# A change to a kernel

A Trainium2 kernel in raw Bass. Each change is traced through the code before it is run; then its result is given, and at the end why.

## The inputs

The reference program's inputs, by name, type and shape:

~~~text
x: float32 [64, 128, 512]
ctx_2048: float32 [64, 128, 512]
mask_BxS2_bk0: bool [64, 128]
L0_ffn_G: float32 [512, 8]
L0_ffn_gate_w: float32 [8, 64, 512]
L0_ffn_up_w: float32 [8, 64, 512]
L0_ffn_down_w: float32 [8, 512, 64]
L0_ffn_lora_A: float32 [8, 16, 512]
L0_ffn_lora_B: float32 [8, 512, 16]
~~~

## The kernel

This version passes the check below. Parts that the changes do not touch are left out, as marked.

~~~python
from contextlib import ExitStack
import numpy as np
import concourse.bass as bass
from concourse import mybir
F32 = mybir.dt.float32
F32R = mybir.dt.float32r
BF16 = mybir.dt.bfloat16
I32 = mybir.dt.int32
U32 = mybir.dt.uint32
U8 = mybir.dt.uint8
ALU = mybir.AluOpType
ACT = mybir.ActivationFunctionType
AX = mybir.AxisListType
B, S, D = 64, 128, 512
P = 128
KD = D // P
E, FE, R = 8, 64, 16
TOK = B * S
EPS = 1e-5
BIG = 1e30
SCALE = 1.0 / np.sqrt(float(D))
TB = 4
NB = B // TB
EP = E - 1
REGION = TOK + 2 * P
PADS = [REGION * e + P for e in range(EP)]
FIRST = [at + P for at in PADS]
NOWHERE = EP * REGION
ROWS = NOWHERE + P
XW, SHIFT, RSTD, W1, ROW1, W2, ROW2, TOKEN = 520, 512, 513, 514, 515, 516, 517, 518
ZW = D + XW
NQ = TOK // P + EP - 1
GU = 2 * FE + R
WE = KD * GU
Q = FE // 2
KG = 3 * Q
assert 2 * R == Q
BA = 11
KA = TB * BA - (EP - 1)
COVER = TB * BA + 2 * EP
KEPT = 64
GB, EB = 4, 3
assert E <= 1 << EB
GROUPS = [range(at, min(at + GB, hi)) for lo, hi in ((0, KA), (KA, NQ)) for at in range(lo, hi, GB)]
EARLY_GROUPS = -(-KA // GB)
assert COVER <= NQ
GP = 32
SEG = 3 * E
SWEEP = B + 2
WARM = 44, 12
SUMS_AT = sorted([*range(TB * 2 + 3, B, TB), TB * 5 + 1, TB * 9 + 1])
assert len(SUMS_AT) == 2 * E
ADDED_AT = [t + 1 if t % TB == TB - 1 else t for t in SUMS_AT]
TICKS = 2 * NQ + 3
TALLY, EARLY_TABLE = TB * BA + 4, TB * BA + 10
RANKED, SHARED, PACE, TABLE, SKIP = 1, 5, 3, 27, 34
RX, RC, RE = 11, 6, 16
assert RC % 2 == 0
CG, CT = D, D + E
CW = CT + KD * (S + E)
RO, RS = 9, 12
RI = RO + RS
IDENT, BEFORE, BASE, ROW0, LAST0, IOTA, NEXT, PART, SIGN, LOW, IDS, STRIPS, PACK = np.cumsum(
    [0, P, P, 2 * E, 2 * E, 2 * E, E, SEG, 1, 1, 1, TB, 2 * E]).tolist()
NCONST = PACK + len(GROUPS)
def xattn_moe(nc, x, cc, mask, wg, dn, g, consts, out):
    with ExitStack() as stack:
        def sb_of(held, name, shape, dt=F32):
            return held.enter_context(nc.sbuf_tensor(name, [P] + shape, dt))
        def sb(name, shape, dt=F32):
            return sb_of(stack, name, shape, dt)
        def sem(name):
            return stack.enter_context(nc.semaphore(name))
        def bank(name):
            return stack.enter_context(nc.psum_tensor(name, [P, 512], F32))
        bank0, bank1, bank2, bank3 = (bank(f"bank{i}") for i in range(4))
        rd_ps = [stack.enter_context(nc.psum_tensor(f"rd{i}", [P, 1024], F32)) for i in range(2)]
        RD, RG = 256, 768
        xT_ps, sc_ps, pT_ps, rt_ps = bank0, bank1, bank2, bank3
        GMEAN, TABLES, OVER, PROD, STRIP = 128, (64, 256), 448, 0, 128
        hT_ps, gu_ps = (bank0, bank1), (bank2, rd_ps[0][:, 512:1024])
        gT_ps, y_ps = rd_ps[0][:, 0:512], (rd_ps[1][:, 0:512], rd_ps[1][:, 512:1024])
        wg_sb = sb("wg_sb", [E, WE])
        dn_a, dn_b = sb("dn_a", [E, WE], F32R), sb("dn_b", [E, WE], F32R)
        wg_flat, a_flat, b_flat = (w[:].rearrange("p e f -> p (e f)") for w in (wg_sb, dn_a, dn_b))
        g_sb, g_mean = sb("g_sb", [KD, E]), sb("g_mean", [E])
        g_strip, g_parts = sb("g_strip", [KD, GP]), sb("g_parts", [S])
        const_sb = sb("const_sb", [NCONST])
        ident = const_sb[:, IDENT:IDENT + P]
        before, after, ones, tile_of = sb("before", [P], BF16), sb("after", [P], BF16), sb("ones", [P], BF16), sb("tile_of", [B], BF16)
        base = sb("base", [2 * E], BF16)
        nhalf, pause = sb("nhalf", [2, TB]), sb("pause", [2, 2])
        pad, zeros = sb("pad", [ZW]), sb("zeros", [S])
        t1 = sb("t1", [2, KG])
        z_own = sb("z_own", [RO, ZW])
# ... lines 96 to 99 left out
        Z = 16
        counts, filled, n_blocks = sb("counts", [2, E], I32), sb("filled", [2, E], I32), sb("n_blocks", [2, E], I32)
        left_i, total127, filled128 = sb("left_i", [2, E], I32), sb("total127", [2, E]), sb("filled128", [2, E])
        n_left, scan = sb("n_left", [2, E]), [sb(f"scan{i}", [2, Z + SEG]) for i in range(2)]
        starts, past, picked = sb("starts", [2, SEG + 1]), sb("past", [2, SEG]), sb("picked", [2, SEG])
        row_at, jump, jumps = sb("row_at", [2, SEG + 1]), sb("jump", [2, SEG]), sb("jumps", [2])
        bounds, over = sb("bounds", [2, SEG + 1]), sb("over", [2])
        lanes, skip = sb("lanes", [2, COVER - KA], BF16), sb("skip", [2, COVER - KA], I32)
        expert, table, first_row = sb("expert", [2]), sb("table", [4]), sb("first_row", [2, NQ], I32)
        packed = sb("packed", [2, len(GROUPS)], I32)
        with ExitStack() as sweep:
            dn_hi = sb_of(sweep, "dn_hi", [2, D])
            x_sb = sb_of(sweep, "x_sb", [RX, D + E])
            cc_sb = sb_of(sweep, "cc_sb", [RC, CW])
            mask_sb, any_sb = sb_of(sweep, "mask_sb", [S], U8), sb_of(sweep, "any_sb", [1])
            bias, valid = sb_of(sweep, "bias", [S + E], BF16), sb_of(sweep, "valid", [B])
            st1, mv, var = sb_of(sweep, "st1", [2, 6]), sb_of(sweep, "mv", [2, TB, 2]), sb_of(sweep, "var", [2, TB])
            stats = sb_of(sweep, "stats", [2, 2, TB, 6])
            apart, means, sums = (sb_of(sweep, name, [2, TB]) for name in ("apart", "means", "sums"))
            neg, norm = sb_of(sweep, "neg", [2, TB]), sb_of(sweep, "norm", [2, 1, TB, 2])
            std1 = sb_of(sweep, "std1", [2, TB])
            xn, xnT = sb_of(sweep, "xn", [2, D]), sb_of(sweep, "xnT", [2, KD, P])
            masked, rowmin = sb_of(sweep, "masked", [2, S]), sb_of(sweep, "rowmin", [2, 1])
            prob, rowsum, rinv = sb_of(sweep, "prob", [2, S]), sb_of(sweep, "rowsum", [2, 1]), sb_of(sweep, "rinv", [2, 1])
            pT = sb_of(sweep, "pT", [2, S])
            xe = sb_of(sweep, "xe", [RE, XW])
            top, which = sb_of(sweep, "top", [2, TB, E]), sb_of(sweep, "which", [2, TB, E], U32)
            lexp, lsum, linv = sb_of(sweep, "lexp", [TB, E + 2]), sb_of(sweep, "lsum", [TB]), sb_of(sweep, "linv", [TB])
            pair, turned = sb_of(sweep, "pair", [TB, 2]), sb_of(sweep, "turned", [TB])
            hot = sb_of(sweep, "hot", [2, TB, 2 * E], BF16)
            place = sb_of(sweep, "place", [TB, 2, E])
        z_shared = sb("z_shared", [RS, ZW])
        def rows_of(q):
            slot = q % RI
            return z_own[:, slot, :] if slot < RO else z_shared[:, slot - RO, :]
        x1_rows = nc.dram_tensor("x1_rows", (ROWS, XW), F32).ap()
        z_rows = nc.dram_tensor("z_rows", (ROWS, ZW), F32).ap()
        x_loaded = [sem(f"x_loaded{i}") for i in range(RX)]
        cc_loaded = [sem(f"cc_loaded{i}") for i in range(RC)]
        const_loaded, g_loaded, wg_loaded, dn_loaded, dn_hi_ready, dn_low_left, dn_ready = map(
            sem, ("const_loaded", "g_loaded", "wg_loaded", "dn_loaded", "dn_hi_ready", "dn_low_left", "dn_ready"))
        mask_loaded = sem("mask_loaded")
        rested, set_up, ones_set, pad_set, before_ready = sem("rested"), sem("set_up"), sem("ones_set"), sem("pad_set"), sem("before_ready")
        st1_done, mv1_ready, early_step, norm_step, xn_ready = map(sem, ("st1_done", "mv1_ready", "early_step", "norm_step", "xn_ready"))
        x_stats, x1_stats, moment, x_scale_ready, x_norm_ready = map(sem, ("x_stats", "x1_stats", "moment", "x_scale_ready", "x_norm_ready"))
        xT_done, xnT_ready, scores_done = map(sem, ("xT_done", "xnT_ready", "scores_done"))
        any_ready, valid_done, valid_ready, bias_ready = map(sem, ("any_ready", "valid_done", "valid_ready", "bias_ready"))
        masked_ready, prob_ready, rinv_ready = map(sem, ("masked_ready", "prob_ready", "rinv_ready"))
        pT_done, pT_ready, readout_done, x1_ready = map(sem, ("pT_done", "pT_ready", "readout_done", "x1_ready"))
        avg_set, mean_done, mean_ready, g_centred = map(sem, ("avg_set", "mean_done", "mean_ready", "g_centred"))
        strips_done, strips_ready, prod_done, prod_ready, part_ready = map(
            sem, ("strips_done", "strips_ready", "prod_done", "prod_ready", "part_ready"))
        after_set = sem("after_set")
        top_ready, which_ready, pair_ready, gap_step, turn_step, lexp_ready, hot_ready = map(
            sem, ("top_ready", "which_ready", "pair_ready", "gap_step", "turn_step", "lexp_ready", "hot_ready"))
        lsum_ready, linv_ready, count_done, place_ready, row_ready, token_ready, weight_ready = map(
            sem, ("lsum_ready", "linv_ready", "count_done", "place_ready", "row_ready", "token_ready", "weight_ready"))
        x1_scattered = [sem(f"x1_scattered{i}") for i in range(RE // TB)]
        total_done, tab_set, tab_step, table_ready, tabT_done, tabT_ready = map(
            sem, ("total_done", "tab_set", "tab_step", "table_ready", "tabT_done", "tabT_ready"))
        lanes_done, skip_ready = sem("lanes_done"), sem("skip_ready")
        padded = [sem(f"padded{k}") for k in range(2)]
        row_loaded = [sem(f"row_loaded{i}") for i in range(RI)]
        row_left = [sem(f"row_left{i}") for i in range(RI)]
        h_ready, hT_done, hT_ready, gu_done, th_ready, t1_ready, gg_ready, ggT_done, hi_ready, lo_ready, again, y_done, z_ready = map(
            sem, ("h_ready", "hT_done", "hT_ready", "gu_done", "th_ready", "t1_ready", "gg_ready", "ggT_done", "hi_ready", "lo_ready",
                  "again", "y_done", "z_ready"))
        MOMENTS = 6
        def dn_part(i):
            return (dn_a, dn_b)[i % 2][:, i // 2, 0:D]
        def left(q, ring):
            return 16 * (q // ring)
        def all_left(n, slot, ring):
            return 16 * len(range(slot, n, ring))
        early = [(0, 1), (1, 2), (2, TB), (TB, TB + 2), (TB + 2, 2 * TB)]
        def early_group(n):
            return next(i for i, (lo, hi) in enumerate(early) if n < hi)
        def read_ahead(t):
            return {0: [], 1: [4, 5], 2: [6, 7], 3: [8, 9]}.get(t, [t + 6] if t + 6 < B else [])
        def in_sweep(t, stage):
            return 0 <= t - stage < B
        def blocks_of(i):
            return ((0, KA), (KA, NQ))[i]
        def groups_of(i):
            return ((0, EARLY_GROUPS), (EARLY_GROUPS, len(GROUPS)))[i]
        def in_tick(t, stage):
            return t - stage if 0 <= t - stage < 2 * NQ else None
        block = stack.enter_context(nc.Block())
        @block.sync
        def _(sp):
            def load_x(n):
                if n >= RX:
                    sp.wait_ge(x1_ready, n - RX + 1)
                sp.dma_start(x_sb[:, n % RX, 0:D], x[n]).then_inc(x_loaded[n % RX], 16)
            def load_cc(n):
                if n >= RC:
                    sp.wait_ge(readout_done, n - RC + 1)
                sp.dma_start(cc_sb[:, n % RC, :], cc[n]).then_inc(cc_loaded[n % RC], 16)
            load_x(0)
            load_x(1)
            load_x(2)
            load_cc(0)
            load_x(3)
            load_x(4)
            load_cc(1)
            load_x(5)
            load_cc(2)
            load_x(6)
            load_cc(3)
            load_x(7)
            load_x(8)
            load_cc(4)
            load_x(9)
            load_x(10)
            load_cc(5)
            for n in range(5, B):
                if n + 1 < B:
                    load_cc(n + 1)
                if n + 6 < B:
                    load_x(n + 6)
                if n % 6 == 1 and (n - 7) // 6 in range(E):
                    e = (n - 7) // 6
                    sp.dma_start(wg_sb[:, e, :], wg[:, e, :]).then_inc(wg_loaded, 16)
                if n % 6 == 4 and (n - 10) // 6 in range(E):
                    at = (PADS + [NOWHERE])[(n - 10) // 6]
                    if n == 10:
                        sp.wait_ge(pad_set, 2)
                    sp.dma_start(x1_rows[at:at + P, :], pad[:, D:ZW]).then_inc(padded[0], 16)
                if n + 6 in SUMS_AT:
                    i = SUMS_AT.index(n + 6)
                    sp.dma_start(dn_part(i).bitcast(F32), dn[:, i % 2, i // 2, :]).then_inc(dn_loaded, 16)
            def load_block(q):
                k, at = divmod(q, NQ)
                first = sp.value_load(first_row[KEPT:KEPT + 1, k, at:at + 1], min_val=0, max_val=ROWS - P)
                if q >= RI:
                    sp.wait_ge(row_left[q % RI], left(q, RI))
                if k == 0:
                    sp.dma_start(rows_of(q)[:, D:ZW], x1_rows[bass.ds(first, P), :]).then_inc(row_loaded[q % RI], 16)
                else:
                    sp.dma_start(rows_of(q), z_rows[bass.ds(first, P), :]).then_inc(row_loaded[q % RI], 16)
            def scattered(batches):
                for i in range(RE // TB):
                    sp.wait_ge(x1_scattered[i], all_left(batches, i, RE // TB) * TB)
            def blocks_left(n):
                for i in range(RI):
                    sp.wait_ge(row_left[i], all_left(n, i, RI))
            sp.wait_ge(tabT_ready, 1)
            sp.wait_ge(padded[0], 16 * E)
            scattered(BA)
            for q in range(2 * NQ):
                if q == RO:
                    for row in PADS + [NOWHERE]:
                        sp.dma_start(z_rows[row:row + P, :], pad[:]).then_inc(padded[1], 16)
                    sp.wait_ge(x1_ready, B)
                    sp.wait_ge(dn_ready, 2 * E)
                if q == KA:
                    sp.wait_ge(tabT_ready, 2)
                    scattered(NB)
                if q == NQ:
                    blocks_left(COVER)
                    sp.wait_ge(padded[1], 16 * E)
                if q == NQ + KA:
                    blocks_left(NQ)
                load_block(q)
            blocks_left(2 * NQ)
        @block.tensor
        def _(pe):
            def turn_x(n):
                pe.wait_ge(xn_ready, n + 1)
                if n >= 1:
                    pe.wait_ge(xnT_ready, n)
                for k in range(KD):
                    mm = pe.transpose(xT_ps[:, k * P:(k + 1) * P], xn[:, n % 2, k * P:(k + 1) * P], ident)
                mm.then_inc(xT_done, 1)
            def by_feature(n, k, width):
                at = CT + k * (S + E)
                return cc_sb[:, n % RC, at:at + width]
# ... lines 277 to 303 left out
            def context_by_g(i):
                pe.wait_ge(strips_ready, i + 1)
                pe.matmul(rd_ps[0][:, PROD:PROD + 2 * E], g_parts[:], const_sb[:, STRIPS:STRIPS + 2 * E], start=True, stop=True).then_inc(prod_done, 1)
            def mean_g():
                pe.wait_ge(avg_set, 1)
                pe.wait_ge(g_loaded, 16)
                for k in range(KD):
                    mm = pe.matmul(pT_ps[:, GMEAN:GMEAN + E], avg, g_sb[:, k, :], start=(k == 0), stop=(k == KD - 1))
                mm.then_inc(mean_done, 1)
            def turn_prob(n):
                pe.wait_ge(prob_ready, n + 1)
                if n >= 1:
                    pe.wait_ge(pT_ready, n)
                pe.transpose(pT_ps[:, 0:S], prob[:, n % 2, :], ident).then_inc(pT_done, 1)
            def readout(n):
                pe.wait_ge(pT_ready, n + 1)
                pe.wait_ge(prod_ready, n // 2 + 1)
                if n >= 2:
                    pe.wait_ge(x1_ready, n - 1)
                pe.matmul(rd_ps[n % 2][:, RD:512], pT[:, n % 2, :], cc_sb[:, n % RC, 0:512 - RD], start=True, stop=True)
                pe.matmul(rd_ps[n % 2][:, 512:RG + E], pT[:, n % 2, :], cc_sb[:, n % RC, 512 - RD:CT], start=True, stop=True).then_inc(readout_done, 1)
            def add_rest(m):
                pe.wait_ge(place_ready, m + 1)
                if m == 0:
                    pe.wait_ge(after_set, 1)
                counted, chosen = rt_ps[:, 0:TB * 2 * E], hot[:, m % 2, :, :].rearrange("p b f -> p (b f)")
                mm = pe.matmul(counted, after[:], chosen, start=False, stop=False, skip_group_check=True)
                for ahead in range(1, TB):
                    mm = pe.matmul(counted[:, 0:(TB - ahead) * 2 * E], ones[:], chosen[:, ahead * 2 * E:], start=False, stop=(ahead == TB - 1), skip_group_check=True)
                return mm
# ... lines 334 to 349 left out
            def total(m):
                add_rest(m - 1).then_inc(total_done, 1)
            def turn_table(i):
                (lo, hi), (first, last) = blocks_of(i), groups_of(i)
                pe.wait_ge(table_ready, 2 * i + 2)
                for k in range(4):
                    what = const_sb[:, PACK + first:PACK + last] if k < 2 else ident[:, lo:hi]
                    at = TABLES[i] + (k * (last - first) if k < 2 else 2 * (last - first) + (k - 2) * (hi - lo))
                    mm = pe.matmul(rt_ps[:, at:at + what.shape[1]], table[:, k:k + 1].broadcast_to([P, P]), what, start=False, stop=True, skip_group_check=True)
                mm.then_inc(tabT_done, 1)
            def warm_up(n):
                for _ in range(n):
                    pe.matmul(rd_ps[1][:, 512:512 + P], ones[:], ones[:], start=True, stop=True)
            pe.wait_ge(ones_set, 1)
            warm_up(WARM[0])
            pe.wait_ge(const_loaded, 16)
            pe.wait_ge(any_ready, 1)
            pe.matmul(rt_ps[:, 0:B], any_sb[0:B, :].broadcast_to([B, P]), ident[0:B, 0:B], start=True, stop=True).then_inc(valid_done, 1)
# ... lines 368 to 390 left out
            def turn_h(q):
                if q < NQ:
                    pe.wait_ge(h_ready, q + 1)
                else:
                    pe.wait_ge(row_loaded[q % RI], 16 * (q // RI + 1))
                if q >= 2:
                    pe.wait_ge(hT_ready, q - 1)
                for k in range(KD):
                    mm = pe.transpose(hT_ps[q % 2][:, k * P:(k + 1) * P], rows_of(q)[:, k * P:(k + 1) * P], ident)
                mm.then_inc(hT_done, 1)
            word = {}
            def expert_at(q):
                k, at = divmod(q, NQ)
                g = next(i for i, group in enumerate(GROUPS) if at in group)
                if q == 0:
                    pe.wait_ge(tabT_ready, 1)
# ... lines 407 to 411 left out
            def gate_up(q, at):
                pe.wait_ge(hT_ready, q + 1)
                if q >= 2:
                    pe.wait_ge(gg_ready, q - 1)
                for k in range(KD):
                    mm = pe.matmul(gu_ps[q % 2][:, 0:GU], hT[:, q % 2, k, :], wg_flat[:, bass.ds(at + k * GU, GU)], start=(k == 0), stop=(k == KD - 1))
                mm.then_inc(gu_done, 1)
            def turn_gated(q):
                pe.wait_ge(gg_ready, q + 1)
                if q >= 1:
                    pe.wait_ge(lo_ready, q)
                pe.transpose(gT_ps[0:KG, 0:P], gg[:, q % 2, :], ident).then_inc(ggT_done, 1)
            def down(q, at):
                j = q % 2
                pe.wait_ge(lo_ready, q + 1)
                pe.wait_ge(again, q + 1)
                if q >= 2:
                    pe.wait_ge(z_ready, q - 1)
                pe.matmul(y_ps[j][:], ggT_a[:, j, :], a_flat[:, bass.ds(at, D)], start=True, stop=False)
                pe.matmul(y_ps[j][:], ggT_b[:, j, :], b_flat[:, bass.ds(at, D)], start=False, stop=True).then_inc(y_done, 1)
            pe.wait_ge(wg_loaded, 16 * E)
            pe.wait_ge(dn_ready, 2 * E)
            experts = {0: expert_at(0)}
            for t in range(TICKS):
# ... lines 436 to 461 left out
                    pe.matmul(rt_ps[:, OVER:OVER + 2 * (COVER - KA)], ones[:], lanes[:].rearrange("p k q -> p (k q)"), start=False, stop=True, skip_group_check=True).then_inc(lanes_done, 1)
        @block.scalar
        def _(act):
            def keep_xT(n):
                act.wait_ge(xT_done, n + 1)
                if n >= 2:
                    act.wait_ge(scores_done, n - 1)
                act.copy(xnT[:, n % 2, :, :], xT_ps[:].rearrange("p (k s) -> p k s", k=KD)).then_inc(xnT_ready, 1)
            def keep_pT(n):
                act.wait_ge(pT_done, n + 1)
                if n >= 2:
                    act.wait_ge(readout_done, n - 1)
                act.activation(pT[:, n % 2, :], pT_ps[:, 0:S], ACT.Copy, scale=valid[:, n:n + 1]).then_inc(pT_ready, 1)
            def keep_strips(i):
                act.wait_ge(strips_done, i + 1)
                if i >= 1:
                    act.wait_ge(prod_done, i)
                act.copy(g_parts[:], rd_ps[0][:, STRIP:STRIP + S]).then_inc(strips_ready, 1)
            def keep_prod(i):
                slot = 2 * i % RC
                act.wait_ge(prod_done, i + 1)
                act.copy(cc_sb[:, slot:slot + 2, CG:CT], rd_ps[0][:, PROD:PROD + 2 * E].rearrange("p (n e) -> p n e", n=2)).then_inc(prod_ready, 1)
            def normalise_x(n):
                m, b = divmod(n, TB)
                if m < 2:
                    act.wait_ge(early_step, 5 * early_group(n) + 5)
                else:
                    act.wait_ge(x_norm_ready, 2 * (m - 1))
                if n >= 2:
                    act.wait_ge(xT_done, n - 1)
                act.activation(xn[:, n % 2, :], x_sb[:, n % RX, 0:D], ACT.Identity, scale=norm[:, m % 2, 0, b, 1:2],
                               bias=norm[:, m % 2, 0, b, 0:1]).then_inc(xn_ready, 1)
            def down_hi(i):
                act.wait_ge(dn_loaded, 16 * (i + 1))
                if i >= 2:
                    act.wait_ge(dn_ready, i - 1)
                act.activation(dn_hi[:, i % 2, :].bitcast(F32R), dn_part(i).bitcast(F32), ACT.Copy, scale=const_sb[:, SIGN:SIGN + 1]).then_inc(dn_hi_ready, 1)
            def down_left(i):
                act.wait_ge(dn_hi_ready, i + 1)
                act.activation(dn_part(i).bitcast(F32), dn_part(i).bitcast(F32), ACT.Copy, scale=const_sb[:, LOW:LOW + 1]).then_inc(dn_low_left, 1)
            def softmax_exp(n):
                act.wait_ge(masked_ready, n + 1)
                if n >= 2:
                    act.wait_ge(pT_done, n - 1)
                    act.wait_ge(rinv_ready, n - 1)
                act.activation(prob[:, n % 2, :], masked[:, n % 2, :], ACT.Exp, scale=-1.0, bias=rowmin[:, n % 2, :],
                               accum_out=rowsum[:, n % 2, :]).then_inc(prob_ready, 1)
            def router_exp(m):
                act.wait_ge(gap_step, 2 * m + 2)
                act.wait_ge(turn_step, 2 * m + 2)
                act.activation(lexp[:], lexp[:], ACT.Exp).then_inc(lexp_ready, 1)
            act.dma_start(mask_sb[0:B, :], mask).then_inc(mask_loaded, 16)
            act.dma_start(const_sb[:], consts).then_inc(const_loaded, 16)
            act.dma_start(g_sb[:], g).then_inc(g_loaded, 16)
            act.wait_ge(const_loaded, 16)
            act.copy(tile_of[:], ident[:, 0:B]).then_inc(before_ready, 1)
            act.copy(before[:], const_sb[:, BEFORE:BEFORE + P]).then_inc(before_ready, 1)
            act.copy(base[:], const_sb[:, BASE:BASE + 2 * E]).then_inc(before_ready, 1)
            normalise_x(0)
            act.wait_ge(valid_done, 1)
            act.copy(valid[:], rt_ps[:, 0:B]).then_inc(valid_ready, 1)
            act.wait_ge(valid_ready, 1)
            for t in range(SWEEP):
                if in_sweep(t, 2) and t % 2 == 0:
                    keep_strips((t - 2) // 2)
                if in_sweep(t, 2):
                    keep_pT(t - 2)
                if in_sweep(t, 2) and t % 2 == 0:
                    keep_prod((t - 2) // 2)
                if t + 2 in SUMS_AT:
                    down_hi(SUMS_AT.index(t + 2))
                if t in SUMS_AT:
                    down_left(SUMS_AT.index(t))
                if in_sweep(t, 0):
                    keep_xT(t)
# ... lines 537 to 542 left out
            def normalise(q):
                row = rows_of(q)
                act.wait_ge(row_loaded[q % RI], 16 * (q // RI + 1))
                act.activation(row[:, 0:D], row[:, D:2 * D], ACT.Identity, scale=row[:, D + RSTD:D + RSTD + 1],
                               bias=row[:, D + SHIFT:D + SHIFT + 1]).then_inc(h_ready, 1)
            def keep_hT(q):
                act.wait_ge(hT_done, q + 1)
                if q >= 2:
                    act.wait_ge(gu_done, q - 1)
                act.copy(hT[:, q % 2, :, :], hT_ps[q % 2][:].rearrange("p (k s) -> p k s", k=KD)).then_inc(hT_ready, 1)
            def half_tanh(q):
                act.wait_ge(gu_done, q + 1)
                if q >= 2:
                    act.wait_ge(t1_ready, q - 1)
                act.activation(th[:, q % 2, :], gu_ps[q % 2][:, 0:FE], ACT.Tanh, scale=0.5).then_inc(th_ready, 1)
            def gated_hi(q):
                act.wait_ge(ggT_done, q + 1)
                if q >= 2:
                    act.wait_ge(y_done, q - 1)
                act.copy(ggT_a[0:KG, q % 2, :], gT_ps[0:KG, 0:P]).then_inc(hi_ready, 1)
# ... lines 563 to 577 left out
        def _(dve):
            def early_stats(n):
                dve.wait_ge(x_loaded[n % RX], 16 * (n // RX + 1))
                if n >= 2:
                    dve.wait_ge(mv1_ready, n - 1)
                dve.bn_stats(st1[:, n % 2, :], x_sb[:, n % RX, 0:D]).then_inc(st1_done, 1)
            def early_mean(n):
                dve.wait_ge(st1_done, n + 1)
                dve.bn_aggr(mv[:, n // TB, n % TB, :], st1[:, n % 2, :]).then_inc(mv1_ready, 1)
            def stats_x(n):
                m, b = divmod(n, TB)
                dve.wait_ge(x_loaded[n % RX], 16 * (n // RX + 1))
                if m >= 4 and b == 0:
                    dve.wait_ge(moment, MOMENTS * (m - 3))
                dve.bn_stats(stats[:, (m - 1) % 2, 0, b, :], x_sb[:, n % RX, 0:D]).then_inc(x_stats, 1)
            def kinds(j):
                return slice(0 if j + 1 < NB else 1, 2)
            def moment_sums(j):
# ... lines 596 to 604 left out
                dve.tensor_tensor(apart[:, kinds(j), :], of[:, :, :, 1], of[:, :, :, 4], ALU.subtract).then_inc(moment, 1)
                dve.tensor_tensor(means[:, kinds(j), :], of[:, :, :, 1], of[:, :, :, 4], ALU.add).then_inc(moment, 1)
                dve.tensor_tensor(sums[:, kinds(j), :], of[:, :, :, 2], of[:, :, :, 5], ALU.add).then_inc(moment, 1)
            def moment_square(j):
                dve.wait_ge(moment, MOMENTS * (j - 1) + 1)
                dve.scalar_tensor_tensor(out=apart[:, kinds(j), :], in0=apart[:, kinds(j), :], scalar=D / 4.0, in1=apart[:, kinds(j), :],
                                         op0=ALU.mult, op1=ALU.mult).then_inc(moment, 1)
            def moment_add(j):
                dve.wait_ge(moment, MOMENTS * (j - 1) + 4)
                dve.tensor_tensor(sums[:, kinds(j), :], sums[:, kinds(j), :], apart[:, kinds(j), :], ALU.add).then_inc(moment, 1)
            def moment_var(j):
                dve.wait_ge(moment, MOMENTS * (j - 1) + 5)
                dve.tensor_scalar(var[:, kinds(j), :], sums[:, kinds(j), :], 1.0 / D, EPS, ALU.mult, ALU.add).then_inc(moment, 1)
            def x_norm(m):
                dve.wait_ge(x_scale_ready, m - 1)
                dve.wait_ge(moment, MOMENTS * (m - 1))
                dve.wait_ge(part_ready, TB * (m - 1))
                dve.scalar_tensor_tensor(out=norm[:, m % 2, 0, :, 0], in0=means[:, 0, :], scalar=-0.5, in1=norm[:, m % 2, 0, :, 1],
                                         op0=ALU.mult, op1=ALU.mult).then_inc(x_norm_ready, 1)
                dve.tensor_tensor(std1[:, m % 2, :], var[:, 0, :], norm[:, m % 2, 0, :, 1], ALU.mult).then_inc(x_norm_ready, 1)
            def mask_rows():
                dve.wait_ge(mask_loaded, 16)
                dve.tensor_reduce(any_sb[0:B, :], mask_sb[0:B, :], AX.X, ALU.max).then_inc(any_ready, 1)
                dve.memset(bias[:], 0.0).then_inc(bias_ready, 1)
                dve.wait_ge(any_ready, 1)
                dve.wait_ge(bias_ready, 1)
                dve.tensor_scalar(bias[0:B, 0:S], mask_sb[0:B, :], any_sb[0:B, :], BIG, ALU.subtract, ALU.mult).then_inc(bias_ready, 1)
            def mask_scores(n):
                dve.wait_ge(scores_done, n + 1)
                if n >= 2:
                    dve.wait_ge(prob_ready, n - 1)
                dve.tensor_tensor_reduce(masked[:, n % 2, :], sc_ps[:, 0:S], zeros[:], -SCALE, 3e38, ALU.add, ALU.min,
                                         rowmin[:, n % 2, :]).then_inc(masked_ready, 1)
            def keep_part(n):
                m, b = divmod(n, TB)
                dve.tensor_scalar(x_sb[:, n % RX, D:D + E], sc_ps[:, S:S + E], std1[:, m % 2, b:b + 1], None, ALU.mult).then_inc(part_ready, 1)
            def row_weights(n):
                dve.wait_ge(prob_ready, n + 1)
                if n >= 2:
                    dve.wait_ge(x1_ready, n - 1)
                dve.reciprocal(rinv[:, n % 2, :], rowsum[:, n % 2, :]).then_inc(rinv_ready, 1)
            def add_readout(n):
# ... lines 647 to 652 left out
                dve.wait_ge(part_ready, n + 1)
                dve.scalar_tensor_tensor(out=xe[:, n % RE, 0:D + E], in0=rd_ps[n % 2][:, RD:RG + E], scalar=rinv[:, n % 2, :], in1=x_sb[:, n % RX, :],
                                         op0=ALU.mult, op1=ALU.add).then_inc(x1_ready, 1)
            def stats_x1(n):
                m, b = divmod(n, TB)
                dve.wait_ge(x1_ready, n + 1)
                if m >= 2 and b == 0:
                    dve.wait_ge(moment, MOMENTS * (m - 1))
                dve.bn_stats(stats[:, (m + 1) % 2, 1, b, :], xe[:, n % RE, 0:D]).then_inc(x1_stats, 1)
            def slots_of(m):
                at = TB * m % RE
                return slice(at, at + TB)
            def best(n):
                m, b = divmod(n, TB)
                dve.wait_ge(x1_ready, n + 1)
                if m >= 2 and b == 0:
                    dve.wait_ge(gap_step, 2 * (m - 1))
                dve.max(top[:, m % 2, b, :], xe[:, n % RE, D:D + E]).then_inc(top_ready, 1)
            def which_best(n):
                m, b = divmod(n, TB)
                dve.wait_ge(top_ready, n + 1)
                if m >= 2 and b == 0:
                    dve.wait_ge(pair_ready, m - 1)
                dve.max_index(which[:, m % 2, b, :], top[:, m % 2, b, :], xe[:, n % RE, D:D + E]).then_inc(which_ready, 1)
            def choose_pair(m):
                first, second = which[:, m % 2, :, 0], which[:, m % 2, :, 1]
                dve.wait_ge(which_ready, TB * m + TB)
                if m >= 1:
                    dve.wait_ge(turn_step, 2 * m)
                    dve.wait_ge(hot_ready, m)
                dve.tensor_tensor(pair[:, :, 0], first, second, ALU.min)
                dve.tensor_tensor(pair[:, :, 1], first, second, ALU.max)
                dve.tensor_tensor(turned[:], first, second, ALU.is_gt).then_inc(pair_ready, 1)
            def choose_hot(m):
                dve.wait_ge(pair_ready, m + 1)
                if m >= 2:
                    dve.wait_ge(count_done, m)
                dve.tensor_tensor(hot[:, m % 2, :, :].rearrange("p b (k e) -> p b k e", k=2),
                                  pair[:].rearrange("p b (k o) -> p b k o", o=1).broadcast_to([P, TB, 2, E]),
                                  const_sb[:, IOTA:IOTA + E].rearrange("p (b k e) -> p b k e", b=1, k=1).broadcast_to([P, TB, 2, E]),
                                  ALU.is_equal).then_inc(hot_ready, 1)
            def locate_place(m):
                counted = rt_ps[:, 0:TB * 2 * E]
                dve.wait_ge(count_done, m + 1)
                dve.wait_ge(hot_ready, m + 1)
                if m >= 1:
                    dve.wait_ge(row_ready, m)
                dve.tensor_tensor(place[:].rearrange("p b k e -> p (b k e)"), counted, hot[:, m % 2, :, :].rearrange("p b f -> p (b f)"),
                                  ALU.mult).then_inc(place_ready, 1)
            def locate_row(m):
                dve.wait_ge(place_ready, m + 1)
                with nc.allow_low_precision(reason="one row number and zeros, exact in float32"):
                    dve.tensor_reduce(xe[:, slots_of(m), ROW1:ROW2 + 1:2].bitcast(I32), place[:], AX.X, ALU.add).then_inc(row_ready, 1)
            def weigh_sum(m):
                dve.wait_ge(lexp_ready, m + 1)
                dve.tensor_reduce(lsum[:], lexp[:, :, 0:E], AX.X, ALU.add).then_inc(lsum_ready, 1)
            def weigh_inverse(m):
                dve.wait_ge(lsum_ready, m + 1)
                dve.reciprocal(linv[:], lsum[:]).then_inc(linv_ready, 1)
            def weigh_row(m):
                own = slots_of(m)
                dve.wait_ge(linv_ready, m + 1)
                dve.scalar_tensor_tensor(out=xe[:, own, W1:W2 + 1:2], in0=lexp[:, :, E:E + 2], scalar=0.5,
                                         in1=linv[:].rearrange("p (b o) -> p b o", o=1).broadcast_to([P, TB, 2]),
                                         op0=ALU.mult, op1=ALU.mult).then_inc(weight_ready, 1)
            def number(m):
                dve.tensor_scalar(xe[:, slots_of(m), TOKEN].bitcast(I32), const_sb[:, IDS:IDS + TB], float(TB * P * m), None, ALU.add).then_inc(token_ready, 1)
            def centre_g():
                dve.wait_ge(mean_done, 1)
                dve.tensor_copy(g_mean[:], pT_ps[:, GMEAN:GMEAN + E]).then_inc(mean_ready, 1)
                dve.wait_ge(mean_ready, 1)
                dve.tensor_tensor(g_strip[:, :, 0:E], g_sb[:], g_mean[:].rearrange("p (k e) -> p k e", k=1).broadcast_to([P, KD, E]), ALU.subtract).then_inc(g_centred, 1)
            EARLY, LATE = 4, 26
            q_here = const_sb[:, PART:PART + 1]
            def per_pass(at, n):
                return const_sb[:, at:at + 2 * n].rearrange("p (k e) -> p k e", k=2)
            def tally():
                return rt_ps[:, 0:2 * E].rearrange("p (k e) -> p k e", k=2)
            def early_counts():
                dve.wait_ge(tab_set, 5)
                dve.wait_ge(total_done, 1)
                dve.tensor_tensor(counts[:], tally(), per_pass(ROW0, E), ALU.subtract).then_inc(tab_step, 1)
            def early_filled():
                dve.wait_ge(tab_step, 1)
                dve.tensor_scalar(filled[:], counts[:], 7, None, ALU.logical_shift_right).then_inc(tab_step, 1)
            def early_scan():
                dve.wait_ge(tab_step, 2)
                dve.tensor_scalar(scan[0][:, :, Z:Z + E], filled[:], 1.0, None, ALU.mult).then_inc(tab_step, 1)
                dve.tensor_scalar(filled128[:], filled[:], -float(P), None, ALU.mult).then_inc(tab_step, 1)
            def late_counts():
                dve.wait_ge(total_done, 2)
                dve.tensor_tensor(total127[:], tally(), per_pass(LAST0, E), ALU.subtract).then_inc(tab_step, 1)
                dve.wait_ge(tab_step, 17)
                dve.tensor_tensor(left_i[:], total127[:], filled128[:], ALU.add).then_inc(tab_step, 1)
                dve.wait_ge(tab_step, 18)
                dve.tensor_scalar(n_blocks[:], left_i[:], 7, None, ALU.logical_shift_right).then_inc(tab_step, 1)
                dve.wait_ge(tab_step, 19)
                dve.tensor_scalar(n_left[:], n_blocks[:], 1.0, None, ALU.mult).then_inc(tab_step, 1)
            def late_blocks():
                two, others = (scan[0][:, :, Z + i * E:Z + (i + 1) * E] for i in (1, 2))
                dve.tensor_scalar(scan[0][:, :, Z:Z + E], filled[:], 1.0, None, ALU.mult).then_inc(tab_step, 1)
                dve.wait_ge(tab_step, 20)
                dve.tensor_scalar(two, n_left[:], 2.0, None, ALU.min).then_inc(tab_step, 1)
                dve.scalar_tensor_tensor(out=starts[:, :, E:2 * E], in0=n_left[:], scalar=-float(P), in1=total127[:], op0=ALU.mult, op1=ALU.add).then_inc(tab_step, 1)
                dve.wait_ge(tab_step, 23)
                dve.tensor_tensor(others, n_left[:], two, ALU.subtract).then_inc(tab_step, 1)
                dve.tensor_tensor(starts[:, :, E:2 * E], starts[:, :, E:2 * E], per_pass(LAST0, E), ALU.add).then_inc(tab_step, 1)
                dve.wait_ge(tab_step, 25)
                dve.scalar_tensor_tensor(out=starts[:, :, 2 * E:SEG], in0=two, scalar=float(P), in1=starts[:, :, E:2 * E], op0=ALU.mult, op1=ALU.add).then_inc(tab_step, 1)
            def sum_step(done, i, n):
                have, to, step = scan[i % 2], scan[1 - i % 2], 1 << i
                dve.wait_ge(tab_step, done + i)
                dve.tensor_tensor(to[:, :, Z:Z + n], have[:, :, Z:Z + n], have[:, :, Z - step:Z - step + n], ALU.add).then_inc(tab_step, 1)
            def sum_up(done, steps, n):
                for i in range(steps):
                    sum_step(done, i, n)
            def place_blocks(done, n):
                dve.wait_ge(tab_step, done)
                dve.tensor_scalar(past[:, :, 0:n], scan[1][:, :, Z:Z + n], q_here, None, ALU.is_le).then_inc(tab_step, 1)
                dve.tensor_scalar(row_at[:, :, 0:n + 1], scan[1][:, :, Z - 1:Z + n], q_here, -float(P), ALU.subtract, ALU.mult).then_inc(tab_step, 1)
            def place_starts(done, n):
                dve.wait_ge(tab_step, done + 2)
                dve.tensor_tensor(row_at[:, :, 0:n + 1], row_at[:, :, 0:n + 1], starts[:, :, 0:n + 1], ALU.add).then_inc(tab_step, 1)
            def jump_blocks(done, n):
                dve.wait_ge(tab_step, done)
                dve.tensor_tensor(jump[:, :, 0:n], row_at[:, :, 1:n + 1], row_at[:, :, 0:n], ALU.subtract).then_inc(tab_step, 1)
                dve.tensor_tensor(picked[:, :, 0:n], past[:, :, 0:n],
                                  const_sb[:, NEXT:NEXT + n].rearrange("p (k e) -> p k e", k=1).broadcast_to([P, 2, n]), ALU.mult).then_inc(tab_step, 1)
            def jump_past(done, n):
                dve.wait_ge(tab_step, done + 2)
                dve.tensor_tensor(jump[:, :, 0:n], jump[:, :, 0:n], past[:, :, 0:n], ALU.mult).then_inc(tab_step, 1)
                dve.tensor_reduce(expert[:], picked[:, :, 0:n], AX.X, ALU.add).then_inc(tab_step, 1)
            def jump_sums(done, n):
                dve.wait_ge(tab_step, done + 4)
                dve.tensor_reduce(jumps[:], jump[:, :, 0:n], AX.X, ALU.add).then_inc(tab_step, 1)
            def set_table(done):
                dve.wait_ge(tab_step, done)
                dve.tensor_tensor(jumps[:], jumps[:], row_at[:, :, 0], ALU.add).then_inc(tab_step, 1)
                dve.tensor_scalar(table[:, 0:2], expert[:], 1.0, None, ALU.mult).then_inc(table_ready, 1)
            def set_rows(done):
                dve.wait_ge(tab_step, done + 1)
                dve.tensor_scalar(table[:, 2:4], jumps[:], float(NOWHERE), None, ALU.min).then_inc(table_ready, 1)
            def overlap():
                for i in (1, 2):
                    dve.tensor_tensor(bounds[:, :, i * E:i * E + E], per_pass(ROW0, E), filled128[:], ALU.subtract).then_inc(tab_step, 1)
                dve.wait_ge(tab_step, 42)
                dve.tensor_tensor(jump[:], bounds[:, :, 1:], bounds[:, :, 0:SEG], ALU.subtract).then_inc(tab_step, 1)
                dve.wait_ge(tab_step, 43)
                dve.tensor_tensor(jump[:], jump[:], past[:], ALU.mult).then_inc(tab_step, 1)
                dve.wait_ge(tab_step, 44)
                dve.tensor_reduce(over[:], jump[:], AX.X, ALU.add).then_inc(tab_step, 1)
            def overlap_lanes():
                dve.wait_ge(tab_step, 45)
                dve.wait_ge(table_ready, 4)
                dve.tensor_tensor(over[:], over[:], table[:, 2:4], ALU.subtract).then_inc(tab_step, 1)
                dve.wait_ge(tab_step, 46)
                dve.tensor_scalar(over[:], over[:], 0.0, float(P), ALU.max, ALU.min).then_inc(tab_step, 1)
                dve.wait_ge(tab_step, 47)
                for k in range(2):
                    dve.tensor_scalar(lanes[:, k, :], ident[:, KA:COVER], over[:, k:k + 1], None, ALU.mult).then_inc(tab_step, 1)
            def keep_skip():
                dve.wait_ge(lanes_done, 1)
                dve.tensor_scalar(skip[:].rearrange("p k q -> p (k q)"), rt_ps[:, OVER:OVER + 2 * (COVER - KA)], q_here, float(ROWS),
                                  ALU.is_gt, ALU.mult).then_inc(skip_ready, 1)
            def keep_table(i):
                (lo, hi), (first, last) = blocks_of(i), groups_of(i)
                at = TABLES[i] + 2 * (last - first)
                dve.wait_ge(tabT_done, i + 1)
                dve.tensor_copy(packed[KEPT:KEPT + 1, :, first:last], rt_ps[KEPT:KEPT + 1, TABLES[i]:at].rearrange("p (k g) -> p k g", k=2))
                dve.tensor_copy(first_row[KEPT:KEPT + 1, :, lo:hi],
                                rt_ps[KEPT:KEPT + 1, at:at + 2 * (hi - lo)].rearrange("p (k q) -> p k q", k=2)).then_inc(tabT_ready, 1)
            dve.memset(zeros[:], 0.0)
            dve.memset(g_strip[:, :, E:GP], 0.0).then_inc(g_centred, 1)
            dve.memset(scan[0][:], 0.0).then_inc(tab_set, 1)
            dve.memset(scan[1][:], 0.0).then_inc(tab_set, 1)
            dve.memset(starts[:], float(NOWHERE)).then_inc(tab_set, 1)
            dve.memset(bounds[:], 0.0).then_inc(tab_set, 1)
            early_stats(0)
# ... lines 831 to 837 left out
            for t in range(SWEEP):
# ... lines 839 to 913 left out
                if t == 1:
                    dve.wait_ge(tab_set, 4)
                    dve.wait_ge(const_loaded, 16)
                    dve.tensor_copy(starts[:, :, 0:E], per_pass(ROW0, E)).then_inc(tab_set, 1)
                if in_sweep(t, 2):
# ... lines 919 to 933 left out
            def twice(rows):
                return bass.AP(tensor=rows.tensor, offset=rows.offset, ap=[list(rows.ap[0]), [Q, 2], [1, Q + R]])
            def halves(rows):
                return rows.rearrange("p (i c) -> p i c", c=Q)
            def gated(q):
# ... lines 939 to 942 left out
                dve.scalar_tensor_tensor(out=halves(t1[:, j, :])[:, 0:3:2, :], in0=halves(th[:, j, :]), scalar=1.0, in1=halves(gu_ps[j][:, 0:FE]),
                                         op0=ALU.add, op1=ALU.mult).then_inc(t1_ready, 1)
                dve.wait_ge(t1_ready, q + 1)
                if q >= 2:
# ... lines 947 to 949 left out
            def gated_lo(q):
                dve.wait_ge(hi_ready, q + 1)
                if q >= 2:
                    dve.wait_ge(y_done, q - 1)
                dve.tensor_tensor(ggT_b[0:KG, q % 2, :], gT_ps[0:KG, 0:P], ggT_a[0:KG, q % 2, :].bitcast(F32), ALU.subtract).then_inc(lo_ready, 1)
            def gated_again(q):
                dve.tensor_copy(ggT_a[KG:P, q % 2, :], ggT_a[0:Q, q % 2, :].bitcast(F32))
                dve.tensor_copy(ggT_b[KG:P, q % 2, :], ggT_a[2 * Q:KG, q % 2, :].bitcast(F32)).then_inc(again, 1)
            def add_expert(q):
                (k, at), row = divmod(q, NQ), rows_of(q)
                weight, to = D + (W1, W2)[k], D + (ROW2, TOKEN)[k]
                dve.wait_ge(y_done, q + 1)
                if KA <= at < COVER:
                    dve.wait_ge(skip_ready, 1)
                    place_at = row[:, to:to + 1].bitcast(I32)
                    dve.tensor_tensor(place_at, place_at, skip[:, k, at - KA:at - KA + 1], ALU.add)
                dve.scalar_tensor_tensor(out=row[:, D:2 * D], in0=y_ps[q % 2][:], scalar=row[:, weight:weight + 1], in1=row[:, D:2 * D],
                                         op0=ALU.mult, op1=ALU.add).then_inc(z_ready, 1)
            dve.memset(t1[:, :, Q:2 * Q], 2.0)
            for t in range(TICKS):
# ... lines 970 to 1010 left out
        def _(pool):
            def early_norms(i):
# ... lines 1013 to 1015 left out
                if i >= 1:
                    pool.wait_ge(early_step, done)
                pool.tensor_scalar(var[:, 0, b], mv[:, m, b, 1], EPS, None, ALU.add).then_inc(early_step, 1)
                pool.tensor_scalar(neg[:, 0, b], mv[:, m, b, 0], -1.0, None, ALU.mult).then_inc(early_step, 1)
                pool.wait_ge(early_step, done + 2)
# ... lines 1021 to 1024 left out
            def x_scale(m):
                pool.wait_ge(moment, MOMENTS * (m - 1))
                pool.wait_ge(xn_ready, TB * (m - 1))
                pool.tensor_tensor(norm[:, m % 2, 0, :, 1], var[:, 0, :], nhalf[:, 0, :], ALU.pow).then_inc(x_scale_ready, 1)
            def norms(m):
# ... lines 1030 to 1034 left out
                pool.tensor_scalar(neg[:, 1, :], means[:, 1, :], -0.5, None, ALU.mult).then_inc(norm_step, 1)
                pool.tensor_tensor(xe[:, own, RSTD], var[:, 1, :], nhalf[:, 1, :], ALU.pow).then_inc(norm_step, 1)
                pool.wait_ge(norm_step, 3 * m + 2)
                pool.tensor_tensor(xe[:, own, SHIFT], neg[:, 1, :], xe[:, own, RSTD], ALU.mult).then_inc(norm_step, 1)
            def gaps(m):
                mine = top[:, m % 2, :, :]
                own = slice(TB * m % RE, TB * m % RE + TB)
                pool.wait_ge(norm_step, 3 * m + 3)
                if m >= 1:
                    pool.wait_ge(weight_ready, m)
                pool.tensor_tensor(lexp[:, :, 0:E], mine, mine[:, :, 0:1].broadcast_to([P, TB, E]), ALU.subtract).then_inc(gap_step, 1)
                pool.wait_ge(gap_step, 2 * m + 1)
                pool.tensor_tensor(lexp[:, :, 0:E], lexp[:, :, 0:E], xe[:, own, RSTD:RSTD + 1].broadcast_to([P, TB, E]), ALU.mult).then_inc(gap_step, 1)
            def rows_at(row, at):
                return bass.IndirectOffsetOnAxis(ap=row[:, at:at + 1].bitcast(I32), axis=0)
            def turn_gaps(m):
                pool.wait_ge(gap_step, 2 * m + 2)
                pool.wait_ge(pair_ready, m + 1)
                pool.tensor_tensor(lexp[:, :, E], lexp[:, :, 1], turned[:], ALU.mult).then_inc(turn_step, 1)
                pool.wait_ge(turn_step, 2 * m + 1)
                pool.tensor_tensor(lexp[:, :, E + 1], lexp[:, :, 1], lexp[:, :, E], ALU.subtract).then_inc(turn_step, 1)
            def scatter_x1(n):
                m, row = n // TB, xe[:, n % RE, :]
                pool.wait_ge(row_ready, m + 1)
                pool.wait_ge(norm_step, 3 * m + 3)
                pool.wait_ge(token_ready, m + 1)
                pool.wait_ge(weight_ready, m + 1)
                pool.indirect_dma_start(out=x1_rows[:, :], out_offset=rows_at(row, ROW1), in_=row, in_offset=None,
                                        bounds_check=ROWS - 1, oob_is_err=False).then_inc(x1_scattered[m % (RE // TB)], 16)
            def rest(i):
                if i >= 1:
                    pool.wait_ge(rested, i)
                pool.tensor_tensor(pause[:, 1, :], pause[:, 0, :], nhalf[:, 0, 0:2], ALU.pow).then_inc(rested, 1)
            def down_parts(i):
                pool.wait_ge(dn_low_left, i + 1)
                pool.tensor_tensor(dn_part(i), dn_part(i).bitcast(F32), dn_hi[:, i % 2, :], ALU.add).then_inc(dn_ready, 1)
            def scatter_block(q):
                row = rows_of(q)
                pool.wait_ge(z_ready, q + 1)
                if q < NQ:
                    pool.indirect_dma_start(out=z_rows[:, :], out_offset=rows_at(row, D + ROW2), in_=row, in_offset=None,
                                            bounds_check=ROWS - 1, oob_is_err=False).then_inc(row_left[q % RI], 16)
                else:
                    pool.indirect_dma_start(out=out[:, :], out_offset=rows_at(row, D + TOKEN), in_=row[:, D:2 * D], in_offset=None,
                                            bounds_check=TOK - 1, oob_is_err=False).then_inc(row_left[q % RI], 16)
# ... lines 1080 to 1087 left out
            pool.wait_ge(pad_set, 1)
            pool.wait_ge(const_loaded, 16)
            pool.tensor_scalar(after[:], const_sb[:, BEFORE:BEFORE + P], -1.0, 1.0, ALU.mult, ALU.add).then_inc(after_set, 1)
            pool.tensor_scalar(pad[:, D + ROW2:D + TOKEN + 1].bitcast(I32), const_sb[:, PART:PART + 1].broadcast_to([P, 2]), float(ROWS), None, ALU.add).then_inc(pad_set, 1)
            for t in range(SWEEP):
                if in_sweep(t, 10):
# ... lines 1094 to 1121 left out
def kernel(x, ctx_2048, mask_BxS2_bk0, L0_ffn_G, L0_ffn_gate_w, L0_ffn_up_w, L0_ffn_down_w, L0_ffn_lora_A, L0_ffn_lora_B):
# ... lines 1123 to 1143 left out
    consts[:, NEXT:NEXT + SEG] = np.tile(np.append(np.ones(E - 1), 1 - E), 3)
# ... lines 1145 to 1157 left out
    args = [nc.dram_tensor(n, a.shape, mybir.dt.from_np(a.dtype), kind="ExternalInput").ap() for n, a in arrays.items()]
    args.append(nc.dram_tensor("out_x", (TOK, D), F32, kind="ExternalOutput").ap())
# ... lines 1160 to 1162 left out
~~~

## The check

Each version is built for the chip and then run in the instruction-level simulator with its race detector on. The run must end, and the outputs must be finite and agree with the reference within bounds. A version can fail by a data race, a semaphore race, a deadlock, NaN or inf, wrong values, a read of memory that it has not written, or a refusal by the build. The simulator fills memory that was never written with NaN and refuses most reads of bytes that still belong to an earlier tile.

## Change 1, to the kernel above

~~~diff
--- before.py
+++ after.py
@@ -48,9 +48,10 @@
 SEG = 3 * E
 SWEEP = B + 2
 WARM = 44, 12
-SUMS_AT = sorted([*range(TB * 2 + 3, B, TB), TB * 5 + 1, TB * 9 + 1])
+SUMS_AT = [TB + 3, TB * 2 + 1, *range(TB * 2 + 3, B, TB)]
 assert len(SUMS_AT) == 2 * E
 ADDED_AT = [t + 1 if t % TB == TB - 1 else t for t in SUMS_AT]
+WEIGHTS_AT = [max(t - 6, TB + 1 + i) for i, t in enumerate(SUMS_AT)]
 TICKS = 2 * NQ + 3
 TALLY, EARLY_TABLE = TB * BA + 4, TB * BA + 10
 RANKED, SHARED, PACE, TABLE, SKIP = 1, 5, 3, 27, 34
@@ -225,8 +226,8 @@
                     if n == 10:
                         sp.wait_ge(pad_set, 2)
                     sp.dma_start(x1_rows[at:at + P, :], pad[:, D:ZW]).then_inc(padded[0], 16)
-                if n + 6 in SUMS_AT:
-                    i = SUMS_AT.index(n + 6)
+                if n in WEIGHTS_AT:
+                    i = WEIGHTS_AT.index(n)
                     sp.dma_start(dn_part(i).bitcast(F32), dn[:, i % 2, i // 2, :]).then_inc(dn_loaded, 16)
             def load_block(q):
                 k, at = divmod(q, NQ)
@@ -716,7 +717,8 @@
                                          in1=linv[:].rearrange("p (b o) -> p b o", o=1).broadcast_to([P, TB, 2]),
                                          op0=ALU.mult, op1=ALU.mult).then_inc(weight_ready, 1)
             def number(m):
-                dve.tensor_scalar(xe[:, slots_of(m), TOKEN].bitcast(I32), const_sb[:, IDS:IDS + TB], float(TB * P * m), None, ALU.add).then_inc(token_ready, 1)
+                dve.scalar_tensor_tensor(out=xe[:, slots_of(m), TOKEN].bitcast(I32), in0=const_sb[:, IDS:IDS + TB], scalar=float(TB * P * m),
+                                         in1=zeros[:, 0:TB], op0=ALU.add, op1=ALU.add).then_inc(token_ready, 1)
             def centre_g():
                 dve.wait_ge(mean_done, 1)
                 dve.tensor_copy(g_mean[:], pT_ps[:, GMEAN:GMEAN + E]).then_inc(mean_ready, 1)
~~~

### Trace

1. Hunks in order.
   - Constants: `SUMS_AT` changes its first entries, and the new `WEIGHTS_AT` is derived from it. `ADDED_AT` follows by its formula. These touch the ticks of `down_hi`, `down_left` and `down_parts`, over `dn_a`, `dn_b`, `dn_hi`, `dn_loaded`, `dn_hi_ready`, `dn_low_left` and `dn_ready`.
   - SP loop: the `dn` load moves from `n + 6 in SUMS_AT` to `n in WEIGHTS_AT`.
   - `number`: `tensor_scalar` becomes `scalar_tensor_tensor` with `in1=zeros[:, 0:TB]`. It touches `xe` column TOKEN, `const_sb` IDS and `zeros`.

2. List values. `range(11, 64, 4)` gives 11, 15, ..., 63, which is 14 entries. With 7 and 9 there are 16 = 2·E, so the assert holds and the list is ascending. `ADDED_AT` is 8, 9, 12, 16, ..., 64. All are distinct and below SWEEP = 66. `WEIGHTS_AT` takes max(1,5)=5, max(3,6)=6, max(5,7)=7, max(9,8)=9, then 13, 17, ..., 57. All are distinct and lie in SP's `range(5, B)`, so each of the 16 loads is issued once, in index order.

3. Do the loads arrive for ACT without a cycle? `down_hi(i)` runs at `t + 2 in SUMS_AT`: ticks 5, 7, 9, 13, ..., 61. At n=5 SP first passes `load_cc(6)` (readout_done >= 1) and `load_x(11)` (x1_ready >= 1), which are token 0's work at stage 2. ACT needs load 0 at tick 5. Load 1 at n=6 needs x1_ready >= 2, and ACT wants it at tick 7. Load 2 at n=7 needs 3, for tick 9. Load 3 at n=9 needs 5, for tick 13. The last, n=57, needs `load_cc(58)` with readout_done >= 53 and `load_x(63)` with x1_ready >= 53, for tick 61. Each is several ticks earlier than its consumer. The old formula would have put load 0 at n=1, which the loop never visits; the `max` covers that.

4. Does `dn_hi` get overwritten early? ACT order is hi0 at 5, hi1 then left0 at 7, hi2 then left1 at 9, left2 at 11, hi3 at 13. `down_hi(2)` writes slot 0 and waits `act.wait_ge(dn_ready, i - 1)`, so `down_parts(0)` must be done. `down_hi(3)` waits for 2, given by `down_parts(1)`. Within one part, `down_left` waits dn_hi_ready and `down_parts` waits dn_low_left. Slot use is closed by these waits.

5. Could hi2 at ACT tick 9 deadlock on `down_parts(0)` at Pool tick 8? That needs left0 from ACT tick 7, which precedes hi2 in ACT's queue. Most of the Pool loop body is left out, so what precedes `down_parts` at tick 8 is not visible. The earlier list had 19, 21, 23: hi4 at tick 21 waited dn_ready >= 3 from tick 20, with the same residue modulo TB and the same one-tick margin. Tick 8 itself falls at the edge of the early batches, and `x_scale(2)` may sit there. Its printed waits are moment >= 6 and xn_ready >= 4, both early work. No cycle shows.

6. Is `dn_loaded` now a semaphore race? Loads at 5, 6, 7 can be in flight together, and `down_hi(i)` waits 16·(i+1). The Trainium skill warns that DMAs in flight sharing a semaphore can fill each other's count. Was that overlap new? Formerly loads at n=13, 15, 17 served hi at ticks 17, 19, 21. SP at n=15 is held only by readout and x1 of token 10, whose `keep_pT` is at ACT tick 12, before the wait at 17. So overlapping loads under this count were already admitted by the check; the kind of overlap is unchanged, only its depth. On silicon the hazard stays; under this check it is a residual risk.

7. Who else owns the destination that early? `dn_part(i)` is `dn_a` or `dn_b` columns 0:512 of 576, allocated on the outer stack and not shared with `z_shared`. The printed readers, `down`, follow `pe.wait_ge(dn_ready, 2 * E)`. The reuse of sweep memory still waits `sp.wait_ge(dn_ready, 2 * E)`; the last `down_parts` stays at tick 64.

8. `number` operands: out is [P,4] strided int32, in0 is IDS with TB=4 columns, in1 is four of 128 zero columns. Both inputs start at partition 0, so the two-input quadrant hazard is absent. Values reach 8191 at most, exact in fp32, and adding 0.0 changes nothing.

9. Is `zeros` written before `number` reads it? `dve.memset(zeros[:], 0.0)` has no increment, and the skill says same-engine order alone does not make a read safe. It precedes the memsets that raise tab_set, and at t == 1 DVE runs `dve.wait_ge(tab_set, 4)` beside `dve.wait_ge(const_loaded, 16)`. VectorE is strict FIFO, so tab_set 4 covers the earlier memset. The call of `number` is left out; it reads `const_sb` and so belongs after a const wait. No printed line rewrites `zeros`.

10. Weighing: no certain fault is found. The riskiest new access is the earlier `dn` traffic with hi2 reusing `dn_hi` slot 0 at tick 9, closed by `act.wait_ge(dn_ready, i - 1)`. Residual doubt lies in the shared `dn_loaded` count and the unseen Pool order at ticks 8 and 9. The forecast is a pass.

Verdict before the run: it passes the check (chance of passing: 85 in 100).

### Result

The version failed with a semaphore race.

~~~text
SemaphoreRace: Activation (I-12159) waits for semaphore $120 dn_loaded >= 16, which can be met by SP (I-73) (incremented it to 16) and also by SP (I-84) (incremented it to 48): on hardware the wait may pass after either.
~~~

## Trying a fix

Step 6 names this fault on `dn_loaded` but weighs it too lightly: Activation's I-12159 is `down_hi(0)` waiting for 16 at tick 5, SP's I-73 is load 0 (n=5), I-84 load 2 (n=7). Here the loads in flight get separate counts; three rotating semaphores supply them.

~~~diff
--- before.py
+++ after.py
@@ -140,4 +140,5 @@
         const_loaded, g_loaded, wg_loaded, dn_loaded, dn_hi_ready, dn_low_left, dn_ready = map(
             sem, ("const_loaded", "g_loaded", "wg_loaded", "dn_loaded", "dn_hi_ready", "dn_low_left", "dn_ready"))
+        dn_loaded = [dn_loaded, sem("dn_loaded1"), sem("dn_loaded2")]
         mask_loaded = sem("mask_loaded")
         rested, set_up, ones_set, pad_set, before_ready = sem("rested"), sem("set_up"), sem("ones_set"), sem("pad_set"), sem("before_ready")
@@ -229,5 +230,5 @@
                 if n in WEIGHTS_AT:
                     i = WEIGHTS_AT.index(n)
-                    sp.dma_start(dn_part(i).bitcast(F32), dn[:, i % 2, i // 2, :]).then_inc(dn_loaded, 16)
+                    sp.dma_start(dn_part(i).bitcast(F32), dn[:, i % 2, i // 2, :]).then_inc(dn_loaded[i % 3], 16)
             def load_block(q):
                 k, at = divmod(q, NQ)
@@ -494,5 +495,5 @@
                                bias=norm[:, m % 2, 0, b, 0:1]).then_inc(xn_ready, 1)
             def down_hi(i):
-                act.wait_ge(dn_loaded, 16 * (i + 1))
+                act.wait_ge(dn_loaded[i % 3], 16 * (i // 3 + 1))
                 if i >= 2:
                     act.wait_ge(dn_ready, i - 1)
~~~

Load `i + 3` reuses the count of load `i`. Load 3 at n=9 first waits `readout_done >= 5`, hence `keep_pT(4)` at ACT tick 6, after `down_hi(0)` at tick 5. Load 4 follows tick 10 against 7, load 5 tick 14 against 9; later ones have more room still. Two semaphores would leave load 2 unordered. The risks are two added semaphores, a left-out use of `dn_loaded`, and a hidden fault around Pool's tick 8; a pass is likely. Chance of passing: 85 in 100.

The patched version passed the check.

The run confirms that rotating three counts removes the reported race and hides no second fault that this check finds; the patched version was not run on a chip. It cures the fault and gives nothing up but two semaphores: the loads keep the places that `WEIGHTS_AT` gives them. The forecast's "later ones have more room still" is false: from load 5 on, each has the same five ticks.

## Why change 1 failed

An increment that a wait does not count is safe if ordered after that wait or after the increments counted. The rule rests on the Trainium skill's DMA page: engines finish independently, and DMAs in flight can fill each other's count. The message shows that load 2's increment is ordered neither after the wait of `down_hi(0)` nor after load 0's increments. On a chip, `down_hi(0)` could read part of `dn_part(0)` before it lands; this kernel was not run on one.

The trace in hindsight. Step 6 went wrong. It cited the right rule, then closed with "overlapping loads under this count were already admitted by the check; the kind of overlap is unchanged", inferring safety from an earlier pass. The test needed was whether any line orders load 2 after the wait of `down_hi(0)` or after load 0's increments. The `readout_done >= 3` gate at n=7 reaches back only to `keep_prod(1)` at ACT tick 4, one tick short of that wait.

Its arithmetic on the older kernel holds: by the printed waits, the loads at n=15 and n=17 need not come after `down_hi(2)` at tick 17, which waits for the load at n=13. What spared that version is shown neither by the message nor by the printed lines, and its pass proves nothing for a chip.

Step 3 checked only that loads arrive early enough, not that they arrive too early for a shared count. Step 10 then demoted the real fault to residual doubt. The patched version passed with `zeros` and `dn_hi` handled as steps 4 and 9 left them.

To carry over. When a change moves DMA loads earlier under one shared semaphore, check for each wait whose counted loads can still be in flight that every later load on that semaphore is ordered after the wait, or after the increments that the wait counts; an earlier simulator pass with overlapping loads does not close the question.
